# A change to a kernel

A Trainium2 kernel in raw Bass. Each change is traced through the code before it is run; then its result is given, and at the end why.

## The inputs

From the reference program:

~~~python
kernel_name = 'mk_adaln_d1_jaxref_r8_d32ec3'
_drawn_inputs = setup_inputs
def setup_inputs(seed: int=0):
    np.random.seed(seed)
    _w = jnp.asarray
    def _L0_attn_setup():
        import jax, jax.numpy as jnp
        import numpy as np
        DIM = 128
        NUM_HEADS = 16
        DIM_HEAD = 64
        INNER = NUM_HEADS * DIM_HEAD
        def rotate_half(t):
            x1, x2 = jnp.split(t, 2, axis=-1)
            return jnp.concatenate([-x2, x1], axis=-1)
        def rope_pos(n, d, dtype=jnp.float32):
            inv_freq = 1.0 / 10000.0 ** (jnp.arange(0, d, 2, dtype=jnp.float32) / d)
            freqs = jnp.arange(n, dtype=jnp.float32)[:, None] * inv_freq[None, :]
            return jnp.concatenate([freqs, freqs], axis=-1).astype(dtype)
        def apply_rope(pos, t):
            return t * jnp.cos(pos) + rotate_half(t) * jnp.sin(pos)
        key = jax.random.key(seed)
        k1, k2, k3, k4 = jax.random.split(key, 4)
        b, n = (2, 256)
        x = jax.random.normal(k1, (b, n, DIM), dtype=jnp.float32)
        s = DIM ** (-0.5)
        Wq = jax.random.normal(k2, (DIM, INNER), dtype=jnp.float32) * s
        Wkv = jax.random.normal(k3, (DIM, 2 * DIM_HEAD), dtype=jnp.float32) * s
        Wo = jax.random.normal(k4, (INNER, DIM), dtype=jnp.float32) * INNER ** (-0.5)
        return {'x': x, 'Wq': Wq, 'Wkv': Wkv, 'Wo': Wo}
    _L0_attn_in = _L0_attn_setup()
    def _L0_ffn_setup():
        import jax, jax.numpy as jnp
        import numpy as np
        TOP_K = 2
        N_EXPERTS = 8
        key = jax.random.key(seed)
        k1, k2, k3, k4 = jax.random.split(key, 4)
        B, C, L, O, E = (8, 512, 128, 128, N_EXPERTS)
        scale = 1.0 / np.sqrt(L)
        return {'x': jax.random.normal(k1, (B, C, L), dtype=jnp.float32), 'gate_w': jax.random.normal(k2, (E, L), dtype=jnp.float32) * scale, 'expert_w': jax.random.normal(k3, (E, O, L), dtype=jnp.float32) * scale, 'expert_b': jax.random.normal(k4, (E, O), dtype=jnp.float32) * scale}
    _L0_ffn_in = _L0_ffn_setup()
    _L0_c = _w((lambda *s: np.random.randn(*s).astype(np.float32) * 0.05)(2, 128))
    _L0_wmod = _w((lambda *s: np.random.randn(*s).astype(np.float32) * 0.05)(128, 6 * 128) * 128 ** (-0.5))
    _d = {'L0_attn_x': _L0_attn_in['x'], 'L0_attn_Wq': _L0_attn_in['Wq'], 'L0_attn_Wkv': _L0_attn_in['Wkv'], 'L0_attn_Wo': _L0_attn_in['Wo'], 'L0_ffn_gate_w': _L0_ffn_in['gate_w'], 'L0_ffn_expert_w': _L0_ffn_in['expert_w'], 'L0_ffn_expert_b': _L0_ffn_in['expert_b'], 'L0_c': _L0_c, 'L0_wmod': _L0_wmod}
    _x0 = _d['L0_attn_x']
    _d['L0_attn_x'] = jax.random.normal(jax.random.fold_in(jax.random.key(seed), 1), (2, 1024, 128), dtype=_x0.dtype)
    del _x0
    return _d
def setup_inputs(seed=0):
    import zlib
    import numpy as np
    out = dict(_drawn_inputs(seed))
    spreads = {}
    factors = {'L0_ffn_expert_b': 6.066}
    for name, (base, spread) in spreads.items():
        noise = np.random.default_rng([zlib.crc32(name.encode()), seed]).standard_normal(out[name].shape)
        drawn = base * np.exp(spread * noise) if base else spread * noise
        out[name] = jnp.asarray(drawn.astype(out[name].dtype))
    for name, factor in factors.items():
        out[name] = (out[name] * factor).astype(out[name].dtype)
    return out
~~~

## The kernel

This version passes the check below. Parts that the changes do not touch are left out, as marked.

~~~python
import numpy as np
import concourse.bass as bass
from concourse import mybir
from contextlib import ExitStack
B, N, DIM = 2, 1024, 128
HEADS, DH = 16, 64
HALF = DH // 2
EXPERTS, TOPK = 8, 2
T = 128
TILES = N // T
PAIRS = HEADS // 2
STEPS = PAIRS * B
TOTAL = TILES * STEPS
BANK = 512
# ... lines 15 to 17 left out
SA, CA, GA, SB, CB, GB = range(6)
# ... lines 19 to 21 left out
def uses(j):
    return 1 if blocks(j) <= 4 else 2
def stages(j, step):
    table = {
        0: [("kv", j + 1)],
        1: [("wo", j - 1), ("comb_T", j - 2)],
        8: [("norm1_T", j + 2), ("bias", j - 2)],
# ... lines 29 to 43 stand in the diff
        at_stage[name, t] = (a, b)
        a, b = a + FILLS[name][0], b + FILLS[name][1]
    for name, t in HEAD:
        stage(name, t)
    for j in range(TILES):
        for step in range(STEPS):
            at_step[j, step] = (a, b)
            a, b = a + uses(j), b + uses(j)
# ... lines 52 to 57 left out
RSTD = {(1, 0): 1, (1, 1): 2}
# ... lines 59 to 64 left out
def added(t, n):
    return n + (t * (STEPS + B) + B)
# ... lines 67 to 70 left out
        step, first = step
# ... lines 72 to 85 left out
def build(nc, x, wq, wkv, wo, gate, expert_w, expert_b, c_t, wmod,
# ... lines 87 to 90 left out
    with ctx:
        def sb(name, shape, dt=f32):
            return ctx.enter_context(nc.sbuf_tensor(name, shape, dt))
        def bank(name, shape):
            return ctx.enter_context(nc.psum_tensor(name, shape, f32))
        def sem(name):
            return ctx.enter_context(nc.semaphore(name))
# ... lines 98 to 103 left out
        eb_sb = sb("eb_sb", [EXPERTS, DIM])
        wmod_sb = sb("wmod_sb", [DIM, 6 * DIM])
        c_sb = sb("c_sb", [DIM, B])
        cosq_sb, sinq_sb, cosk_sb, sink_sb = (sb(n, [T, TILES, DH]) for n in ("cosq", "sinq", "cosk", "sink"))
        ident_sb = sb("ident_sb", [T, T])
        mask_sb = sb("mask_sb", [T, T])
        ident_r = sb("ident_r", [T, T], f32r)
# ... lines 111 to 116 stand in the diff
        silu_rows = sb("silu_rows", [DIM, B, T])
        mod_cols = sb("mod_cols", [DIM, 4, B])
        gates = sb("gates", [T, 2, B, DIM])
        gate_tmp = sb("gate_tmp", [T, 3, 2 * B * DIM])
        stats = sb("stats", [T, B, 6])
        mean_var = sb("mean_var", [T, B, 2])
        var_eps = sb("var_eps", [T, B])
        rstd = sb("rstd", [T, B])
# ... lines 125 to 139 left out
        wide_cos = sb("wide_cos", [T, 2, HEADS // 2, DH])
        wide_sin = sb("wide_sin", [T, 2, HEADS // 2, DH])
        q_split = sb("q_split", [T, 2, B, PAIRS, 2, 2, DH], f32r)
# ... lines 143 to 148 left out
        recips = [sb(f"recips{i}", [T, 2]) for i in range(B)]
        recip_rows = [sb(f"recip_rows{i}", [T, 2, DH]) for i in range(B)]
# ... lines 151 to 154 left out
        sorted_l = sb("sorted_l", [T, B, 8])
        neg_top = sb("neg_top", [T, B])
        e_sorted = sb("e_sorted", [T, B, 8])
        e_sum = sb("e_sum", [T, B])
# ... lines 159 to 169 left out
        S = [bank(f"S{h}", [T, N]) for h in range(2)]
        bankA = bank("bankA", [T, BANK])
        bankB = bank("bankB", [T, BANK])
        o_ps = bank("o_ps", [T, BANK])
        q_ps = bank("q_ps", [T, BANK])
        o_out, o_query, o_expert, o_recip = (o_ps[:, i * T:(i + 1) * T] for i in range(4))
        def last_bank(t, half, b):
            if t == TILES - 1:
                return S[b][:, half * BANK:(half + 1) * BANK]
            return (S[half][:, BANK:2 * BANK], (o_ps, q_ps)[half][:])[b]
        def halves_swapped(columns):
# ... lines 181 to 188 stand in the diff
        stats_ready = sem("stats_ready")
        rstd_ready = sem("rstd_ready")
        normed1_ready = sem("normed1_ready")
        normed2_ready = sem("normed2_ready")
        fullA, fullB = sem("fullA"), sem("fullB")
        freeA, freeB = sem("freeA"), sem("freeB")
        k_parts = sem("k_parts")
        k_ready = sem("k_ready")
        wide_parts, wide_sum, wide_high = sem("wide_parts"), sem("wide_sum"), sem("wide_high")
        wide_ready = sem("wide_ready")
# ... lines 199 to 210 left out
        recips_ready = sem("recips_ready")
        rows_ready = sem("rows_ready")
# ... lines 213 to 220 left out
        sorted_ready = sem("sorted_ready")
        router_exp = sem("router_exp")
        comb_ready = sem("comb_ready")
        y_added = sem("y_added")
# ... lines 225 to 230 left out
        def _(sp):
            x_v = x.rearrange("b (j p) d -> p b j d", p=T)
            for b in range(B):
                sp.dma_start(x_sb[:, b, 0:2, :], x_v[:, b, 0:2, :]).then_inc(loaded["x0"], 16)
            sp.dma_start(ident_sb[:], ident).then_inc(loaded["consts"], 16)
            sp.dma_start(wkv_sb[:], wkv).then_inc(loaded["w"], 16)
            sp.dma_start(wq_sb[:], wq).then_inc(loaded["w"], 16)
            sp.dma_start(cosq_sb[:], cos_q.rearrange("(j p) d -> p j d", p=T)).then_inc(loaded["tables"], 16)
            sp.dma_start(sinq_sb[:], sin_q.rearrange("(j p) d -> p j d", p=T)).then_inc(loaded["tables"], 16)
            for b in range(B):
                sp.dma_start(x_sb[:, b, 2:TILES, :], x_v[:, b, 2:TILES, :]).then_inc(loaded["x1"], 16)
            sp.dma_start(wo_sb[:], wo.rearrange("(h p) d -> p h d", p=2 * DH)).then_inc(loaded["late"], 16)
            sp.dma_start(we_sb[:], expert_w).then_inc(loaded["late"], 16)
            sp.dma_start(gate_sb[:], gate).then_inc(loaded["late"], 16)
            sp.dma_start(eb_sb[:], expert_b).then_inc(loaded["late"], 16)
            def feed(j, hp, b, s):
                if not (isinstance(s, int) and s < 2):
                    sp.wait_ge(q_turned, s - 1)
                sp.dma_start(q_feed[b][:].bitcast(f32).rearrange("p h d -> p (h d)"),
                             q_split[:, j % 2, b].bitcast(f32).rearrange("p n h s d -> p (n h s d)")
                             [:, bass.ds(hp * 4 * DH, 4 * DH)]).then_inc(q_fed[b], 16)
            def store(t):
                for b in range(B):
                    if t == TILES - 1:
                        sp.wait_ge(out_last, b + 1)
                    else:
                        sp.wait_ge(out_ready, B * t + b + 1)
                    sp.dma_start(out[b, t * T:(t + 1) * T, :], (y_last if t == TILES - 1 else out_sb)[b][:]).then_inc(stored, 16)
            for j in range(TILES):
                if j == 0:
                    sp.wait_ge(wide_ready, 2)
                else:
                    sp.wait_ge(q_ready, (j - 1) * STEPS + 2)
                for b in range(B):
                    feed(j, 0, b, j * STEPS + b)
                if j >= 1:
                    sp.wait_ge(q_ready, (j - 1) * STEPS + PAIRS)
                with sp.Fori(1, PAIRS // 2) as hp:
                    for b in range(B):
                        feed(j, hp, b, hp * 2 + (j * STEPS + b))
                if j == 0:
# ... lines 272 to 289 stand in the diff
                    pe.wait_ge(qT_ready, s)
                turned = q_ps[:].bitcast(f32r)
                nc.tensor.transpose(turned[:, 0:T], q_feed[b][:, 0, :], ident_r[:])
                nc.tensor.transpose(turned[:, T:2 * T], q_feed[b][:, 1, :], ident_r[:]).then_inc(q_turned, 1)
            def qk(j, s, b, h):
                if h == 0:
                    pe.wait_ge(qT_ready, s + 1)
                if not (isinstance(s, int) and s < 1):
                    pe.wait_ge(probs[h], s)
                width = blocks(j) * T
                at, pieces = score_chunks(j)
                for c0, c1 in pieces:
                    nc.tensor.matmul(S[h][:, at + c0:at + c1], qT[b][:, h, :], k_stack[:, 0, b, c0:c1],
                                     start=True, stop=False)
                    nc.tensor.matmul(S[h][:, at + c0:at + c1], qT[b][:, h, :], k_stack[:, 1, b, c0:c1],
                                     start=False, stop=(c1 < width))
                nc.tensor.matmul(S[h][:, at + width - T:at + width], ident_bf[:], mask_bf[:],
                                 start=False, stop=True).then_inc(scores[h], 1)
# ... lines 308 to 321 left out
            def product_read(j, step):
                if isinstance(step, int) and step == 0:
                    if j >= 3:
                        pe.wait_ge(y_added, added(j - 3, STEPS))
                elif j >= 2:
                    pe.wait_ge(y_added, step + added(j - 2, 0))
# ... lines 328 to 342 left out
            def pv(j, s, step, b):
                pe.wait_ge(rows_ready, s + 1)
                nc.tensor.transpose(o_recip, recip_rows[b][:].rearrange("p h d -> p (h d)"), ident_sb[:])
                a_count, b_count = bank_counts(j, step)
                pe.wait_ge(freeA, a_count + uses(j))
                pe.wait_ge(freeB, b_count + uses(j))
# ... lines 349 to 355 left out
            def stage(name, t):
# ... lines 357 to 363 left out
                elif name == "kv":
                    pe.wait_ge(freeA, AT_STAGE["norm1_T", t][0] + 1)
# ... lines 366 to 369 left out
                    last.then_inc(fullB, 1)
# ... lines 371 to 385 left out
                elif name == "wo":
                    pe.wait_ge(o_free, (t + 1) * STEPS)
# ... lines 388 to 393 left out
                elif name == "norm2_T":
# ... lines 395 to 398 left out
                    last.then_inc(fullB, 1)
                elif name == "router":
                    nb_ = AT_STAGE["norm2_T", t][1]
                    pe.wait_ge(freeB, nb_ + 1)
# ... lines 403 to 407 left out
                elif name == "comb_T":
# ... lines 409 to 412 left out
                    last.then_inc(fullB, 1)
                elif name == "bias":
                    pe.wait_ge(freeB, AT_STAGE["comb_T", t][1] + 1)
# ... lines 416 to 432 left out
            def one_step(j, step, at, hp, b, prev, nxt):
# ... lines 434 to 436 left out
                for h in range(2):
# ... lines 438 to 440 left out
                    if h == 0 and isinstance(s, int) and s == TOTAL - 1:
                        last_projection(0, 0, PAIRS - 1)
                side_work(j, s, step, hp, b, prev is None)
                if prev is not None:
                    pv(prev[0], s - 1, prev[1], 1 - b)
            pe.wait_ge(silu_ready, 1)
            for n, m in enumerate((SA, CA, SB, CB)):
# ... lines 448 to 469 stand in the diff
                        with pe.Fori(step[0] // 2, step[1] // 2) as hp:
                            for b in range(B):
                                at = hp * 2 + b
                                one_step(j, at, (at, step[0]), hp, b, (j, (at - 1, step[0])), j)
                        continue
                    prev = (j, step - 1) if step else ((j - 1, STEPS - 1) if j else None)
                    nxt = j if step < STEPS - 1 else (j + 1 if j + 1 < TILES else None)
                    if step == STEPS - 1 and nxt is not None:
                        pe.wait_ge(freeA, AT_STAGE["k_T", nxt][0] + 1)
                    one_step(j, step, step, step // 2, step % 2, prev, nxt)
                    if step == 0 and j == 1:
                        pe.wait_ge(loaded["late"], 64)
# ... lines 482 to 486 left out
            pe.wait_ge(y_added, added(TILES - 3, STEPS))
# ... lines 488 to 502 left out
            stage(*TAIL[4])
            stage(*TAIL[5])
        @block.scalar
# ... lines 506 to 514 stand in the diff
            def keep_probs(j, s, at, b, h):
                a, _ = bank_counts(j, at)
                if uses(j) == 1 and h == 1:
# ... lines 518 to 520 left out
                if not (isinstance(s, int) and s < 2):
                    act.wait_ge(o_full, s)
                nc.scalar.copy(PT[b][h][:, 0:cols], bankA[:, 0:cols]).then_inc(freeA, 1)
            def exponential(j, s, b, h, turned):
# ... lines 525 to 528 left out
                nc.scalar.activation(P[h][:, 0:width], S[h][:, at:at + width], ACT.Exp,
                                     bias=least[:, h:h + 1], scale=-1.0,
                                     accum_out=sums[b][:, h:h + 1]).then_inc(probs[h], 1)
            def one_step(j, step, at, b, nxt):
# ... lines 533 to 536 left out
                for h in range(2):
                    keep_probs(j, s, at, b, h)
                    if nxt is not None:
# ... lines 540 to 543 left out
                        if not (isinstance(s, int) and s < 1):
                            act.wait_ge(recips_ready, s)
                        exponential(nxt, s + 1, 1 - b, h, turned)
            def stage(name, t):
                a, b = AT_STAGE[name, t]
                if name == "norm1_T":
                    act.wait_ge(fullA, a + 1)
                    if t == 0:
                        act.wait_ge(freeA, 1)
                    for i in range(B):
                        last = nc.scalar.activation(h1T[:, t % 2, i, :], bankA[:, i * T:(i + 1) * T], ACT.Identity,
                                                    bias=mod_cols[:, 0, i:i + 1], scale=mod_cols[:, 1, i:i + 1])
                    last.then_inc(freeA, 1)
                elif name == "norm2_T":
                    act.wait_ge(fullB, b + 1)
                    for i in range(B):
# ... lines 560 to 586 stand in the diff
            turn_queries(0, 0)
            turn_queries(1, 1)
            for h in range(2):
                exponential(0, 0, 0, h, None)
            for j in range(TILES):
                for step in plan(j):
                    if isinstance(step, tuple):
                        with act.Fori(step[0] // 2, step[1] // 2) as hp:
                            for b in range(B):
                                one_step(j, hp * 2 + b, (hp * 2 + b, step[0]), b, j)
                        continue
                    nxt = j if step < STEPS - 1 else (j + 1 if j + 1 < TILES else None)
# ... lines 599 to 604 stand in the diff
        def _(dve):
            links = [0]
            def link(ins):
# ... lines 608 to 615 left out
            def keep_probs(j, s, at, b, h):
                _, bc = bank_counts(j, at)
                if uses(j) == 1 and h == 0:
                    return
                first = 0 if uses(j) == 1 else 4
                cols = (blocks(j) - first) * T
                dve.wait_ge(fullB, bc + 1 if uses(j) == 1 else bc + (h + 1))
                if not (isinstance(s, int) and s < 2):
                    dve.wait_ge(o_full, s)
                nc.vector.tensor_copy(PT[b][h][:, first * T:first * T + cols], bankB[:, 0:cols]).then_inc(freeB, 1)
            def reciprocals(s, b):
                dve.wait_ge(probs[1], s + 1)
                if not (isinstance(s, int) and s < 2):
                    dve.wait_ge(rows_ready, s - 1)
                nc.vector.reciprocal(recips[b][:], sums[b][:]).then_inc(recips_ready, 1)
            def expert(j, step, hp, b):
                dve.wait_ge(y_added, step + (added(j - 2, 0) - 1))
# ... lines 633 to 638 stand in the diff
                    if nxt is not None:
                        smallest(nxt, s + 1, h)
                    keep_probs(j, s, at, b, h)
                    if h == 0 and before is not None:
                        expert(*before)
                reciprocals(s, b)
                outputs(j, step, s, hp, b, prev, prev_hp)
            def outputs(j, step, s, hp, b, prev, prev_hp):
                dve.wait_ge(o_full, s + 1)
                if prev is not None:
                    nc.vector.tensor_copy(recip_cols[:], o_recip).then_inc(cols_ready, 1)
                if j + 1 < TILES:
                    if not (isinstance(s, int) and s < 2):
                        dve.wait_ge(q_ready, s - 1)
                    rope(o_query, rope_cos[:, b], rope_sin[:, b], cosq_sb[:, j + 1, :], sinq_sb[:, j + 1, :], 2)\
                        .then_inc(rope_parts, 1)
                if prev is not None:
                    dve.wait_ge(cols_ready, s)
# ... lines 657 to 662 stand in the diff
                link(last)
                for i in range(B):
                    last = nc.vector.bn_aggr(mean_var_[:, i, :], stats_[:, i, :])
# ... lines 666 to 674 left out
            def norm1(t):
                if t < TILES:
                    dve.wait_ge(rstd_ready, RSTD[1, t])
                    if t >= 1:
                        dve.wait_ge(fullA, AT_STAGE["norm1_T", t - 1][0] + 1)
# ... lines 680 to 683 left out
            def norm2(t):
                dve.wait_ge(rstd_ready, RSTD[2, t])
                normalise(x_sb[:, :, t, :], normed2, mean_var2, rstd2, normed2_ready)
            def rope(columns, dst_cos, dst_sin, cos, sin, heads):
                nc.vector.tensor_tensor(dst_cos, columns.rearrange("p (h d) -> p h d", d=DH),
                                        cos.unsqueeze(1).to_broadcast([T, heads, DH]), ALU.mult)
# ... lines 690 to 695 stand in the diff
                    dve.wait_ge(fullB, b + 1)
                    kv = bankB[:, 0:B * 2 * DH].rearrange("p (b d) -> p b d", b=B)
                    nc.vector.tensor_copy(v_sb[:, :, t, :], kv[:, :, DH:2 * DH])
                    if t >= 1:
                        dve.wait_ge(k_ready, t)
                    for i in range(B):
                        last = rope(bankB[:, i * 2 * DH:i * 2 * DH + DH], k_cos[:, i:i + 1], k_sin[:, i:i + 1],
                                    cosk_sb[:, t, :], sink_sb[:, t, :], 1)
# ... lines 704 to 723 stand in the diff
                                            gates[:, 0], ALU.mult).then_inc(freeA, 1)
                elif name == "router":
# ... lines 726 to 732 left out
                    nc.vector.tensor_scalar(neg_top[:], sorted_l[:, :, 0], -1.0, None, ALU.mult).then_inc(sorted_ready, 1)
                    for i in range(B):
                        last = nc.vector.max_index(top_idx[:, i, :], sorted_l[:, i, :], logits[:, i, :])
                    link(last)
                    link(nc.vector.tensor_copy(top_idx_f[:], top_idx[:]))
                elif name == "comb_T":
                    dve.wait_ge(fullB, b + 1)
                    nc.vector.tensor_copy(combT[:], bankB[0:EXPERTS, 0:B * T].rearrange("p (b t) -> p b t", b=B))\
                        .then_inc(freeB, 1)
                elif name == "bias":
                    dve.wait_ge(fullA, a + 1)
                    if t < TILES - 2:
                        dve.wait_ge(y_added, added(t, PAIRS))
                        for i in range(B):
                            last = nc.vector.tensor_tensor(y[i][:], y[i][:], bankA[:, i * DIM:(i + 1) * DIM], ALU.add)
                    else:
                        for i in range(B):
                            last = nc.vector.tensor_copy(y[i][:], bankA[:, i * DIM:(i + 1) * DIM])
# ... lines 751 to 768 left out
                        ins.then_inc(summed, 1)
            def gate_y(t, i):
# ... lines 771 to 777 stand in the diff
                                             e_rec[:].unsqueeze(2).to_broadcast([T, B, TOPK]), ALU.mult))
                for i in range(B):
                    for k in range(TOPK):
# ... lines 781 to 786 stand in the diff
                nc.vector.tensor_tensor(comb[t % 2][:], comb_k[:, :, 0, :], comb_k[:, :, 1, :], ALU.add).then_inc(comb_ready, 1)
                dve.wait_ge(comb_ready, t + 1)
            dve.wait_ge(loaded["x0"], 16 * B)
# ... lines 790 to 794 left out
            nc.vector.tensor_copy(silu_rows[:], silu[:, 2, :].unsqueeze(2).to_broadcast([DIM, B, T])).then_inc(silu_ready, 1)
            norm1(0)
            dve.wait_ge(fullA, 1)
# ... lines 798 to 810 stand in the diff
            def gate_rows():
                g = gate_tmp[:, 2, :]
                link(nc.vector.tensor_scalar(gate_tmp[:, 0, :], g, -1.0, None, ALU.mult))
                link(nc.vector.tensor_tensor(gate_tmp[:, 1, :], g, gate_tmp[:, 0, :], ALU.max))
                nc.vector.tensor_scalar(gate_tmp[:, 1, :], gate_tmp[:, 1, :], 0.25, None, ALU.max)
                link(nc.vector.tensor_scalar(gate_tmp[:, 0, :], g, 0.0, 2.0, ALU.is_ge, ALU.mult))
                link(nc.vector.tensor_scalar(gate_tmp[:, 0, :], gate_tmp[:, 0, :], -1.0, None, ALU.add))
                link(nc.vector.tensor_tensor(gates[:].rearrange("p g b d -> p (g b d)"), gate_tmp[:, 0, :],
                                             gate_tmp[:, 1, :], ALU.mult))
            for j in range(TILES):
                for step in plan(j):
                    if isinstance(step, tuple):
# ... lines 823 to 829 stand in the diff
                                norm2_stats(j - 1)
                        continue
                    prev = j if step else (j - 1 if j else None)
# ... lines 833 to 843 stand in the diff
                            gate_y(j - 3, i)
                    if step == 0 and j >= 2:
# ... lines 846 to 861 stand in the diff
                gate_y(TILES - 3, i)
            def last_attention(i):
                tile_ = x_sb[:, i, TILES - 1, :]
                dve.wait_ge(wo_last, i + 1)
                nc.vector.tensor_tensor(attn[:, i, :], S[i][:, 0:DIM], gates[:, 0, i, :], ALU.mult)\
# ... lines 867 to 876 left out
            outputs(TILES - 1, STEPS, TOTAL, None, 0, TILES - 1, PAIRS - 1)
            last_attention(1)
            combine_weights(TILES - 2)
            norm2(TILES - 1)
            stage(*TAIL[0])
            stage(*TAIL[1])
# ... lines 883 to 888 stand in the diff
            for i in range(B):
                gate_y(TILES - 2, i)
            stage(*TAIL[4])
            sum_products(TILES - 1, 0, EXPERTS)
            dve.wait_ge(summed, summed_before(TILES, 0, 0))
            dve.wait_ge(fullA, AT_STAGE["bias", TILES - 1][0] + 1)
# ... lines 895 to 900 left out
        def _(pool):
# ... lines 902 to 906 left out
            def inverse_deviation(count, mean_var_, var_eps_, rstd_):
                pool.wait_ge(stats_ready, count)
                link(nc.gpsimd.tensor_scalar(var_eps_[:], mean_var_[:, :, 1], EPS, None, ALU.add))
                nc.gpsimd.tensor_tensor(rstd_[:], var_eps_[:], minus_half[:], ALU.pow).then_inc(rstd_ready, 1)
            def keys(t):
                pool.wait_ge(freeB, AT_STAGE["kv", t][1] + 1)
                if t >= 1:
                    pool.wait_ge(fullA, AT_STAGE["k_T", t - 1][0] + 1)
# ... lines 915 to 917 left out
                nc.gpsimd.tensor_tensor(k_split[:, :, 1, :], k_cos[:], k_split[:, :, 0, :].bitcast(f32),
                                        ALU.subtract).then_inc(k_ready, 1)
            def wide_queries(c):
                for i in range(B):
                    a, b = AT_STAGE[("q_first", "q_second")[c], 0]
                    pool.wait_ge((freeA, freeB)[i], (a, b)[i] + 1)
                    nc.gpsimd.tensor_tensor(wide_cos[:, i], wide_cos[:, i], wide_sin[:, i], ALU.add).then_inc(wide_sum, 1)
            def query_pair(j, step, hp, b):
# ... lines 926 to 930 left out
                nc.gpsimd.tensor_copy(pair[:, :, :, 0, :], rope_cos[:, b].unsqueeze(1)).then_inc(rope_high, 1)
                pool.wait_ge(rope_high, n)
                nc.gpsimd.tensor_tensor(pair[:, :, :, 1, :], rope_cos[:, b].unsqueeze(1),
                                        pair[:, :, :, 0, :].bitcast(f32), ALU.subtract).then_inc(q_ready, 1)
            def rows(s, b):
                pool.wait_ge(recips_ready, s + 1)
                if not (isinstance(s, int) and s < 2):
                    pool.wait_ge(o_full, s)
                nc.gpsimd.tensor_tensor(recip_rows[b][:], recips[b][:].unsqueeze(2).to_broadcast([T, 2, DH]),
                                        ones[:], ALU.mult).then_inc(rows_ready, 1)
# ... lines 941 to 943 left out
            def result(t, i):
                pool.wait_ge(y_ready, B * t + i + 1)
# ... lines 946 to 952 stand in the diff
            inverse_deviation(RSTD[1, 0], mean_var, var_eps, rstd)
# ... lines 954 to 960 stand in the diff
                for step in plan(j):
                    if isinstance(step, tuple):
                        with pool.Fori(step[0] // 2, step[1] // 2) as hp:
                            for b in range(B):
                                rows(hp * 2 + (j * STEPS + b), b)
                                if j + 1 < TILES:
# ... lines 967 to 985 stand in the diff
            for i in range(B):
                result(TILES - 2, i)
def rope_tables():
    inv_freq = (1.0 / np.power(np.float32(10000.0), np.arange(0, DH, 2, dtype=np.float32) / np.float32(DH))).astype(np.float32)
# ... lines 990 to 994 left out
def kernel(L0_attn_x, L0_attn_Wq, L0_attn_Wkv, L0_attn_Wo, L0_ffn_gate_w, L0_ffn_expert_w, L0_ffn_expert_b,
# ... lines 996 to 998 left out
    cos_q, sin_q, cos_k, sin_k = rope_tables()
    later = np.arange(T)[None, :] > np.arange(T)[:, None]
# ... lines 1001 to 1017 left out
~~~

## The check

Each version is built for the chip and then run in the instruction-level simulator with its race detector on. The run must end, and the outputs must be finite and agree with the reference within bounds. A version can fail by a data race, a semaphore race, a deadlock, NaN or inf, wrong values, a read of memory that it has not written, or a refusal by the build. The simulator fills memory that was never written with NaN and refuses most reads of bytes that still belong to an earlier tile.

## Change 1, to the kernel above

~~~diff
--- before.py
+++ after.py
@@ -29,15 +29,17 @@
         9: [("norm2_T", j - 1), ("k_T", j + 1)],
         14: [("router", j - 1)],
     }
+    if j == 0:
+        table[0] = [("q_second", 0), ("kv", 1)]
     return [(name, t) for name, t in table.get(step, []) if 0 <= t < TILES]
-HEAD = [("norm1_T", 0), ("kv", 0), ("q_first", 0), ("q_second", 0), ("k_T", 0), ("norm1_T", 1)]
+HEAD = [("norm1_T", 0), ("kv", 0), ("q_first", 0), ("k_T", 0), ("norm1_T", 1)]
 TAIL = [("comb_T", TILES - 2), ("bias", TILES - 2), ("norm2_T", TILES - 1), ("router", TILES - 1),
         ("comb_T", TILES - 1), ("bias", TILES - 1)]
 FILLS = {"norm1_T": (1, 0), "kv": (0, 1), "q_first": (1, 1), "q_second": (1, 1), "k_T": (1, 0),
          "wo": (1, 0), "norm2_T": (0, 1), "router": (1, 0), "comb_T": (0, 1),
          "bias": (1, 0)}
 def ledger():
-    a, b = 1, 1
+    a, b = 1, 0
     at_step, at_stage = {}, {}
     def stage(name, t):
         nonlocal a, b
@@ -111,6 +113,7 @@
         ident_bf = sb("ident_bf", [T, T], bf16)
         mask_bf = sb("mask_bf", [T, T], bf16)
         minus_half = sb("minus_half", [T, B])
+        warm = sb("warm", [T, B])
         ones = sb("ones", [T, 2, DH])
         iota_sb = sb("iota_sb", [T, EXPERTS])
         silu = sb("silu", [DIM, 3, B])
@@ -181,8 +184,11 @@
             (pitch, parts), (_, n) = columns.ap
             return bass.AP(tensor=columns.tensor, offset=columns.offset + HALF,
                            ap=[[pitch, parts], [DH, n // DH], [-HALF, 2], [1, HALF]])
-        loaded = {n: sem(f"loaded_{n}") for n in ("x0", "x1", "mod", "tables", "consts", "w", "late")}
+        loaded = {n: sem(f"loaded_{n}") for n in ("x0", "x1", "mod", "tables", "consts", "w", "by_pool", "late")}
+        gates_full = sem("gates_full")
+        gates_read = sem("gates_read")
         masks_ready = sem("masks_ready")
+        halves_ready = sem("halves_ready")
         consts_ready = sem("consts_ready")
         silu_exp = sem("silu_exp")
         silu_ready = sem("silu_ready")
@@ -272,18 +278,19 @@
                     sp.wait_ge(wide_ready, 4)
                 else:
                     sp.wait_ge(q_ready, j * STEPS)
-                if j >= 3:
-                    store(j - 3)
                 with sp.Fori(PAIRS // 2, PAIRS) as hp:
                     for b in range(B):
                         feed(j, hp, b, hp * 2 + (j * STEPS + b))
+                if j >= 3:
+                    store(j - 3)
             for t in range(TILES - 3, TILES):
                 store(t)
             sp.wait_ge(stored, 16 * B * TILES)
         @block.tensor
         def _(pe):
             def fill(free, count):
-                pe.wait_ge(free, count)
+                if not (isinstance(count, int) and count < 1):
+                    pe.wait_ge(free, count)
             def queries(s, b):
                 pe.wait_ge(q_fed[b], s * 8 + (16 - 8 * b))
                 if not (isinstance(s, int) and s < 1):
@@ -448,22 +455,25 @@
                 last = nc.tensor.matmul(bankA[:, n * B:(n + 1) * B], wmod_sb[:, m * DIM:(m + 1) * DIM],
                                         silu[:, 2, :], start=True, stop=True)
             last.then_inc(fullA, 1)
-            for n, m in enumerate((GA, GB)):
-                for i in range(B):
-                    last = nc.tensor.matmul(bankB[:, (n * B + i) * DIM:(n * B + i + 1) * DIM], silu_rows[:, i, :],
-                                            wmod_sb[:, m * DIM:(m + 1) * DIM], start=True, stop=True)
-            last.then_inc(fullB, 1)
-            pe.wait_ge(loaded["consts"], 32)
+            pe.wait_ge(loaded["consts"], 16)
             pe.wait_ge(loaded["w"], 32)
             for name, t in HEAD:
                 stage(name, t)
+                if name == "q_first":
+                    for n, m in enumerate((GA, GB)):
+                        for i in range(B):
+                            last = nc.tensor.matmul(S[1][:, (n * B + i) * DIM:(n * B + i + 1) * DIM],
+                                                    silu_rows[:, i, :], wmod_sb[:, m * DIM:(m + 1) * DIM],
+                                                    start=True, stop=True)
+                    last.then_inc(gates_full, 1)
             queries(0, 0)
             queries(1, 1)
             ka, kb = AT_STAGE["k_T", 0]
             pe.wait_ge(freeA, ka + 1)
             pe.wait_ge(masks_ready, 1)
-            for h in range(2):
-                qk(0, 0, 0, h)
+            qk(0, 0, 0, 0)
+            pe.wait_ge(gates_read, 1)
+            qk(0, 0, 0, 1)
             for j in range(TILES):
                 for step in plan(j):
                     if isinstance(step, tuple):
@@ -506,9 +516,6 @@
         def _(act):
             act.dma_start(c_sb[:], c_t).then_inc(loaded["mod"], 16)
             act.dma_start(wmod_sb[:], wmod).then_inc(loaded["mod"], 16)
-            act.dma_start(mask_sb[:], mask).then_inc(loaded["consts"], 16)
-            act.dma_start(cosk_sb[:], cos_k.rearrange("(j p) d -> p j d", p=T)).then_inc(loaded["tables"], 16)
-            act.dma_start(sink_sb[:], sin_k.rearrange("(j p) d -> p j d", p=T)).then_inc(loaded["tables"], 16)
             def turn_queries(s, b):
                 act.wait_ge(q_turned, s + 1)
                 nc.scalar.copy(qT[b][:].rearrange("p h t -> p (h t)"), q_ps[:, 0:2 * T]).then_inc(qT_ready, 1)
@@ -560,27 +567,31 @@
                         last = nc.scalar.activation(h2T[:, t % 2, i, :], bankB[:, i * T:(i + 1) * T], ACT.Identity,
                                                     bias=mod_cols[:, 2, i:i + 1], scale=mod_cols[:, 3, i:i + 1])
                     last.then_inc(freeB, 1)
-                elif name in ("q_first", "q_second"):
-                    c = int(name == "q_second")
-                    for i in range(B):
-                        act.wait_ge(wide_sum, 2 * c + i + 1)
-                        nc.scalar.copy(q_split[:, 0, i, 4 * c:4 * c + 4, :, 0, :].rearrange("p n h d -> p (n h) d"),
-                                       wide_cos[:, i]).then_inc(wide_high, 1)
+                elif name == "q_first":
+                    wide_highs(0)
+                elif name == "router":
+                    act.wait_ge(sorted_ready, t + 1)
+                    for i in range(B):
+                        last = nc.scalar.activation(e_sorted[:, i, :], sorted_l[:, i, :], ACT.Exp,
+                                                    bias=neg_top[:, i:i + 1], accum_out=e_sum[:, i:i + 1])
+                    last.then_inc(router_exp, 1)
                 elif name == "k_T":
                     act.wait_ge(fullA, a + 1)
                     nc.scalar.copy(k_stack[:, :, :, t * T:(t + 1) * T],
                                    bankA[:].rearrange("p (s b t) -> p s b t", s=2, b=B)).then_inc(freeA, 1)
-                elif name == "router":
-                    act.wait_ge(sorted_ready, t + 1)
-                    for i in range(B):
-                        last = nc.scalar.activation(e_sorted[:, i, :], sorted_l[:, i, :], ACT.Exp,
-                                                    bias=neg_top[:, i:i + 1], accum_out=e_sum[:, i:i + 1])
-                    last.then_inc(router_exp, 1)
+            def wide_highs(c):
+                for i in range(B):
+                    act.wait_ge(wide_sum, 2 * c + i + 1)
+                    nc.scalar.copy(q_split[:, 0, i, 4 * c:4 * c + 4, :, 0, :].rearrange("p n h d -> p (n h) d"),
+                                   wide_cos[:, i]).then_inc(wide_high, 1)
+            act.wait_ge(halves_ready, 1)
+            nc.scalar.activation(warm[:], minus_half[:], ACT.Exp)
             act.wait_ge(loaded["mod"], 32)
             nc.scalar.activation(silu[:, 0, :], c_sb[:], ACT.Exp, scale=-1.0).then_inc(silu_exp, 1)
-            act.wait_ge(loaded["consts"], 32)
+            act.wait_ge(loaded["consts"], 16)
             nc.scalar.copy(ident_bf[:], ident_sb[:])
             nc.scalar.copy(ident_r[:], ident_sb[:])
+            act.wait_ge(loaded["by_pool"], 48)
             nc.scalar.copy(mask_bf[:], mask_sb[:]).then_inc(masks_ready, 1)
             for name, t in HEAD:
                 stage(name, t)
@@ -599,6 +610,8 @@
                     one_step(j, step, step, step % 2, nxt)
                     for name, t in stages(j, step):
                         stage(name, t)
+                    if step == 1 and j == 0:
+                        wide_highs(1)
             for name, t in TAIL:
                 stage(name, t)
         @block.vector
@@ -633,6 +646,8 @@
                 nc.vector.scalar_tensor_tensor(out=y[b][:], in0=o_expert, scalar=comb[j % 2][:, b, bass.ds(hp, 1)],
                                                in1=y[b][:], op0=ALU.mult, op1=ALU.add).then_inc(y_added, 1)
                 dve.wait_ge(y_added, step + added(j - 2, 0))
+            def later(j):
+                return uses(j) == 2
             def one_step(j, step, at, hp, b, nxt, prev, prev_hp, before):
                 s = step + j * STEPS
                 for h in range(2):
@@ -657,6 +672,8 @@
                     nc.vector.tensor_tensor(oT[prev % 2][:, 1 - b].rearrange("p h t -> p (h t)")
                                             [:, bass.ds(prev_hp * T, T)],
                                             o_out, recip_cols[:], ALU.mult).then_inc(o_free, 1)
+                if 2 <= j < TILES and not later(j) and not (isinstance(step, int) and step == 0):
+                    expert(j, step, hp, b)
             def norm_stats(tiles, stats_, mean_var_):
                 for i in range(B):
                     last = nc.vector.bn_stats(stats_[:, i, :], tiles[:, i, :])
@@ -690,6 +707,12 @@
                 return nc.vector.tensor_tensor(
                     dst_sin.rearrange("p h (x d) -> p h x d", x=2), halves_swapped(columns),
                     sin.rearrange("p (x d) -> p x d", x=2).unsqueeze(1).to_broadcast([T, heads, 2, HALF]), ALU.mult)
+            def wide_low(c, i):
+                dve.wait_ge(wide_high, 2 * c + i + 1)
+                heads = q_split[:, 0, i, 4 * c:4 * c + 4]
+                nc.vector.tensor_tensor(heads[:, :, :, 1, :].rearrange("p n h d -> p (n h) d"), wide_cos[:, i],
+                                        heads[:, :, :, 0, :].rearrange("p n h d -> p (n h) d").bitcast(f32),
+                                        ALU.subtract).then_inc(wide_ready, 1)
             def stage(name, t):
                 a, b = AT_STAGE[name, t]
                 if name == "kv":
@@ -704,20 +727,15 @@
                     last.then_inc(freeB, 1)
                 elif name in ("q_first", "q_second"):
                     c = int(name == "q_second")
-                    def low(i):
-                        dve.wait_ge(wide_high, 2 * c + i + 1)
-                        heads = q_split[:, 0, i, 4 * c:4 * c + 4]
-                        nc.vector.tensor_tensor(heads[:, :, :, 1, :].rearrange("p n h d -> p (n h) d"), wide_cos[:, i],
-                                                heads[:, :, :, 0, :].rearrange("p n h d -> p (n h) d").bitcast(f32),
-                                                ALU.subtract).then_inc(wide_ready, 1)
                     for i, (bank_, full, free, count) in enumerate(((bankA, fullA, freeA, a), (bankB, fullB, freeB, b))):
                         dve.wait_ge(full, count + 1)
                         if c == 1:
                             dve.wait_ge(wide_ready, i + 1)
                         rope(bank_[:], wide_cos[:, i], wide_sin[:, i], cosq_sb[:, 0, :], sinq_sb[:, 0, :], 8)\
                             .then_inc(free, 1)
-                    for i in range(B):
-                        low(i)
+                    if c == 0:
+                        for i in range(B):
+                            wide_low(0, i)
                 elif name == "wo":
                     dve.wait_ge(fullA, a + 1)
                     nc.vector.tensor_tensor(attn[:], bankA[:, 0:B * DIM].rearrange("p (b d) -> p b d", b=B),
@@ -771,7 +789,7 @@
                 if t >= 1:
                     dve.wait_ge(out_ready, B * (t - 1) + i + 1)
                 nc.vector.tensor_tensor(y_gated[i][:], y[i][:], gates[:, 1, i, :], ALU.mult).then_inc(y_ready, 1)
-            def combine_weights(t):
+            def top_weights(t):
                 dve.wait_ge(router_exp, t + 1)
                 link(nc.vector.reciprocal(e_rec[:], e_sum[:]))
                 link(nc.vector.tensor_tensor(top_w[:], e_sorted[:, :, 0:TOPK],
@@ -781,6 +799,7 @@
                         last = nc.vector.tensor_scalar(comb_k[:, i, k, :], iota_sb[:], top_idx_f[:, i, k:k + 1],
                                                        top_w[:, i, k:k + 1], ALU.is_equal, ALU.mult)
                 link(last)
+            def combine_weights(t):
                 if t >= 2:
                     dve.wait_ge(y_ready, B * (t - 1))
                     dve.wait_ge(fullB, AT_STAGE["comb_T", t - 2][1] + 1)
@@ -798,13 +817,14 @@
             cols = bankA[:, 0:4 * B].rearrange("p (m b) -> p m b", b=B)
             nc.vector.tensor_copy(mod_cols[:, 0:4:2, :], cols[:, 0:4:2, :])
             nc.vector.tensor_scalar_add(mod_cols[:, 1:4:2, :], cols[:, 1:4:2, :], 1.0).then_inc(freeA, 1)
-            dve.wait_ge(fullB, 1)
-            nc.vector.tensor_copy(gate_tmp[:, 2, :], bankB[:]).then_inc(freeB, 1)
-            dve.wait_ge(loaded["tables"], 64)
+            dve.wait_ge(loaded["tables"], 32)
+            dve.wait_ge(loaded["by_pool"], 48)
             norm1_stats(1)
             for name, t in HEAD:
                 if (name, t) == ("norm1_T", 1):
                     norm1(1)
+                    dve.wait_ge(gates_full, 1)
+                    nc.vector.tensor_copy(gate_tmp[:, 2, :], S[1][:, 0:BANK]).then_inc(gates_read, 1)
                 stage(name, t)
             for h in range(2):
                 smallest(0, 0, h)
@@ -823,7 +843,7 @@
                         with dve.Fori(step[0] // 2, step[1] // 2) as hp:
                             for b in range(B):
                                 one_step(j, hp * 2 + b, (hp * 2 + b, step[0]), hp, b, j, j, hp - (1 - b),
-                                         (j, hp * 2 + (b - 1), hp - (1 - b), 1 - b) if j >= 2 else None)
+                                         (j, hp * 2 + (b - 1), hp - (1 - b), 1 - b) if later(j) else None)
                         if step[1] == 8:
                             norm1(j + 2)
                             if j >= 1:
@@ -833,11 +853,14 @@
                     prev_hp = (step - 1) // 2 if step else PAIRS - 1
                     nxt = j if step < STEPS - 1 else (j + 1 if j + 1 < TILES else None)
                     before = None
-                    if step and j >= 2:
+                    if step and later(j):
                         before = (j, step - 1, (step - 1) // 2, 1 - step % 2)
-                    elif j >= 3:
+                    elif not step and j and later(j - 1):
                         before = (j - 1, STEPS - 1, PAIRS - 1, 1)
                     one_step(j, step, step, step // 2, step % 2, nxt, prev, prev_hp, before)
+                    if step == 0:
+                        for name, t in stages(j, step):
+                            stage(name, t)
                     if step == 0 and j >= 3:
                         dve.wait_ge(y_added, added(j - 3, STEPS))
                         for i in range(B):
@@ -846,16 +869,24 @@
                         combine_weights(j - 2)
                         for i in range(B):
                             nc.vector.memset(y[i][:], 0.0).then_inc(y_added, 1)
+                        if not later(j):
+                            expert(j, 0, 0, 0)
                     if step == 0 and j == 0:
                         gate_rows()
                         dve.wait_ge(loaded["x1"], 16 * B)
                         dve.wait_ge(consts_ready, 1)
                     if step == 8 and j >= 1:
                         norm2(j - 1)
-                    for name, t in stages(j, step):
-                        stage(name, t)
-                    if step == 0:
+                    if step:
+                        for name, t in stages(j, step):
+                            stage(name, t)
+                    if step == 1:
                         norm1_stats(j + 2)
+                    if step == 1 and j == 0:
+                        for i in range(B):
+                            wide_low(1, i)
+                    if step == STEPS - 1 and j >= 1:
+                        top_weights(j - 1)
             expert(TILES - 1, STEPS - 1, PAIRS - 1, 1)
             dve.wait_ge(y_added, added(TILES - 3, STEPS))
             for i in range(B):
@@ -883,6 +914,7 @@
             sum_products(TILES - 2, 0, 4)
             stage(*TAIL[3])
             sum_products(TILES - 2, 4, 6)
+            top_weights(TILES - 1)
             combine_weights(TILES - 1)
             sum_products(TILES - 2, 6, EXPERTS)
             dve.wait_ge(summed, summed_before(TILES - 1, 0, 0))
@@ -946,7 +978,11 @@
                 if t >= 1:
                     pool.wait_ge(stored, 16 * B * t)
                 nc.gpsimd.tensor_tensor(out_sb[i][:], y_gated[i][:], x_sb[:, i, t, :], ALU.add).then_inc(out_ready, 1)
-            nc.gpsimd.memset(minus_half[:], -0.5)
+            pool.dma_start(mask_sb[:], mask).then_inc(loaded["by_pool"], 16)
+            pool.dma_start(cosk_sb[:], cos_k.rearrange("(j p) d -> p j d", p=T)).then_inc(loaded["by_pool"], 16)
+            pool.dma_start(sink_sb[:], sin_k.rearrange("(j p) d -> p j d", p=T)).then_inc(loaded["by_pool"], 16)
+            nc.gpsimd.memset(minus_half[:], -0.5).then_inc(halves_ready, 1)
+            pool.wait_ge(halves_ready, 1)
             link(nc.gpsimd.memset(ones[:], 1.0))
             nc.gpsimd.iota(iota_sb[:], pattern=[[1, EXPERTS]], base=0, channel_multiplier=0,
                            allow_small_or_imprecise_dtypes=True).then_inc(consts_ready, 1)
@@ -954,7 +990,6 @@
             inverse_deviation(RSTD[1, 1], mean_var, var_eps, rstd)
             keys(0)
             wide_queries(0)
-            wide_queries(1)
             for j in range(TILES):
                 if 1 <= j < TILES - 1:
                     pool.wait_ge(q_turned, j * STEPS)
@@ -967,19 +1002,21 @@
                                     query_pair(j, hp * 2 + b, hp, b)
                         if step[1] == 8 and j >= 1:
                             inverse_deviation(RSTD[2, j - 1], mean_var2, var_eps2, rstd2)
+                        if step[1] == 8 and j >= 3:
+                            for i in range(B):
+                                result(j - 3, i)
                         continue
                     rows(j * STEPS + step, step % 2)
                     if j + 1 < TILES:
                         query_pair(j, step, step // 2, step % 2)
+                    if step == 0 and j == 0:
+                        wide_queries(1)
                     if step == 0 and j + 1 < TILES:
                         keys(j + 1)
-                    if step == 0 and j + 2 < TILES:
-                        inverse_deviation(RSTD[1, j + 2], mean_var, var_eps, rstd)
                     if step == 1 and j >= 1:
                         residual(j - 1)
-                    if step == 0 and j >= 3:
-                        for i in range(B):
-                            result(j - 3, i)
+                    if step == 1 and j + 2 < TILES:
+                        inverse_deviation(RSTD[1, j + 2], mean_var, var_eps, rstd)
             for i in range(B):
                 result(TILES - 3, i)
             inverse_deviation(RSTD[2, TILES - 1], mean_var2, var_eps2, rstd2)
~~~

### Trace

1. Hunks, in order.
- `stages`: for j=0, step 0 becomes `[("q_second", 0), ("kv", 1)]`. `HEAD` loses q_second. The ledger starts at a, b = 1, 0.
- New `warm` [T, B] tile. New semaphores `by_pool`, `gates_full`, `gates_read`, `halves_ready`.
- SP: `store(j - 3)` moves behind the second feed loop.
- PE: `fill` skips a count of 0. The gate matmuls go to S[1] columns 0:512 after q_first. `consts` waits for 16.
- ACT: three loads leave its queue, `wide_highs` is split out, and a warm-up Exp is added.
- DVE: `later(j)`. Experts of tiles that are not later run at the end of `outputs`. `wide_low` is split out, `combine_weights` splits into `top_weights` plus the rest, step 0 stages come earlier, and `norm1_stats` moves to step 1.
- Pool: three loads, `halves_ready`, `wide_queries(1)` in step 0, `result` after the loop ending at 8, `inverse_deviation(RSTD[1, j + 2])` at step 1.

2. Ledger. HEAD from (1,0): norm1_T 0 at (1,0), kv 0 at (2,0), q_first at (2,1), k_T 0 at (3,2), norm1_T 1 at (4,2), leaving (5,2). The old gate fill of bankB with its `freeB` increment is gone, which matches b=0. kv 0 would fill at count 0, hence the skip. If step 0 is charged before its stages (those ledger lines are left out), it takes (6,3), q_second sits at (6,3) and kv 1 at (7,4).

3. Gates in S[1]. Could scores overwrite them? PE issues `pe.wait_ge(gates_read, 1)` before `qk(0, 0, 0, 1)`, and DVE increments that on its copy. `gate_rows` reads `gate_tmp[:, 2, :]` later on DVE. The scores of S[1] come only after `gates_read`, so the minimum over those scores puts the copy behind a completed semaphore. Settled by the `gates_read` wait.

4. Startup loads. `ident` is now the only `consts` load: 16. `tables` keeps cosq and sinq: 32. mask, cosk and sink give `by_pool` 48, and ACT (before `mask_bf`) and DVE (before the k rope) both wait for the full 48. `warm` reads `minus_half` after `halves_ready`, and nothing reads `warm`. No unwritten byte is read.

5. q_second at step 0. DVE waits `wide_ready` ≥ i+1 before overwriting `wide_cos`, so the first halves are consumed. Pool `wide_queries(1)` waits on `freeA`/`freeB` from that rope. ACT `wide_highs(1)` waits `wide_sum` 3 and 4. DVE `wide_low(1, i)` waits `wide_high` 3 and 4. Does anything cycle? Pool reaches `wide_queries(1)` after `query_pair(0, 0, ...)`, whose rope DVE issued earlier in `outputs`. kv 1 needs `k_ready` 1, from `keys(0)` before the loop. SP needs `wide_ready` 4 only before feeding pair 4, well after step 1. No cycle.

6. Norm statistics. DVE `norm1_stats(j + 2)` and Pool's matching call both move to step 1 and stay ahead of `RSTD[2, j - 1]` after the loop, so the order of `rstd_ready` counts stands.

7. Stores. Pool `result(j - 3)` after step 7 waits `stored` 32*(j-3), filled by `store(j - 4)` at the end of the previous tile. SP stores behind its last feed of the tile, after `out_ready`. `gate_y(j - 3)` needs only results of tile j-4, a tile earlier. This holds together.

8. `top_weights(j - 1)` at step 15 waits `router_exp` j, given at step 14. `comb_k` was last read by `combine_weights(j - 2)` at step 0, which ends with `dve.wait_ge(comb_ready, t + 1)`. The tail has `top_weights(TILES - 1)` before its combine. Closed.

9. Experts, tile 2. With `uses` 1 for at most 4 blocks, tile 2 is not later if `blocks` grows by one per tile, as the S widths suggest. The two memsets bring `y_added` to 2. Expert 0 runs after them and waits for 1 (y[0]'s memset). In general expert n waits `step + (added(j - 2, 0) - 1)` = n+1 before, increments to n+3, and then waits `step + added(j - 2, 0)` = n+2. That last wait covers expert n-1 and not expert n. Experts alternate between y[0] and y[1], so n+1 does cover the previous write of the same y by a memset or an expert. PE at step n+1 waits `step + added(j - 2, 0)` = n+3, covering the PSUM read of expert n.

10. Hand-over to tile 3 and tile 4. Tile 2 ends at 2+16 = 18, equal to `added(0, STEPS)`. For j=4, step 0, `later(3)` is false, so no expert is repeated. For j=5, `later(4)` gives expert 15 of tile 4. Counts agree.

11. Is any other reader of `y` placed by expert count? The bias stage at step 8, tile j, t = j-2: `dve.wait_ge(y_added, added(t, PAIRS))`, then `tensor_tensor(y[i][:], y[i][:], bankA...)`. For j=2, t=0, the wait is for 8+0+2 = 10: memsets and experts 0 to 7. In the old order step 8 ran expert 7 through `before`, so 10 was the last one issued. Now `one_step(2, 8, ...)` ends in `outputs` with `expert(2, 8, 4, 0)`: it reads and writes y[0] and takes `y_added` to 11. Its trailing wait is 8+2 = 10. The bias wait is again 10.

12. Does another line order expert 8 before the bias add on y[0]? Between them stand `norm2(1)`, with a wait on `rstd_ready` from Pool (its input was ready before step 8), and `fullA` from PE. PE's bias matmul waits on `freeB` of comb_T and on bankA being free, through ACT's norm1_T copy. None of these depends on expert 8; PE waits for 11 only at step 9. The body of `normalise` is left out; its printed call ends in `normed2_ready`, for PE. So y[0] is read and rewritten by a DVE instruction that never waited for the earlier write. The Trainium skill's Vector engine page says the DRAIN does not make a same-engine read after write safe and a semaphore is needed; an intervening op hid it on the chip, but that supplies no semaphore order. Tile 3, t=1, repeats it: wait 28, expert 8 makes 29.

13. Tiles from 4 on run expert 7 via `before` at step 8, so the count is exact there. The fault is confined to tiles 2 and 3.

14. Weighing. The startup, store and weight moves close. The expert move leaves the bias wait one increment short on y[0], in every schedule, with no printed line repairing it; an unseen wait in `normalise` is the only doubt. The forecast is that the race detector reports an unordered pair on y[0] at tile 2, step 8.

Verdict before the run: it fails with a data race (chance of passing: 19 in 100).

### Result

The version failed with a data race.

~~~text
RaceCondition: Single-core race (core 0)
READ(y0) without proper synchronization with prior op WRITE(y0) which is DVE instruction #441, but this READ is only synchronized with DVE instructions through #437.
Prior Instruction I-8328 : DVE TensorScalarPtr wait:S[y_added]>=9 out=[dt.float32@y0_set:[[128, 128], [1, 128]]] in=[dt.float32@o_ps_set+256:[[512, 128], [1, 128]], dt.float32@comb0_set+4:[[16, 128], [1, 1]], dt.float32@y0_set:[[128, 128], [1, 128]]] op0=AluOpType.mult reverse0=False op1=AluOpType.add reverse1=False apply_transpose=False is_tensor_scalar_addr=False is_scalar_tensor_tensor=True is_tensor_tensor_scan=False negate_second_output=False  update:S[y_added]++1
Current Instruction I-8335 : DVE TensorTensor wait:S[y_added]>=10 out=[dt.float32@y0_set:[[128, 128], [1, 128]]] in=[dt.float32@y0_set:[[128, 128], [1, 128]], dt.float32@bankA_set:[[512, 128], [1, 128]]] op=AluOpType.add 
~~~

## Trying a fix

Step 12 of the trace found this fault. The prior write is expert 8 of tile 2 (`y_added` >= 9); the current read is the bias add on `y0` (`y_added` >= 10). The repair must count expert 8, giving 11, and 29 on tile 3, but leave later tiles unchanged.

~~~diff
--- before.py
+++ after.py
@@ -761,5 +761,5 @@
                     dve.wait_ge(fullA, a + 1)
                     if t < TILES - 2:
-                        dve.wait_ge(y_added, added(t, PAIRS))
+                        dve.wait_ge(y_added, added(t, PAIRS if later(t + 2) else PAIRS + 1))
                         for i in range(B):
                             last = nc.vector.tensor_tensor(y[i][:], y[i][:], bankA[:, i * DIM:(i + 1) * DIM], ALU.add)
~~~

The bias add on tiles 2 and 3 now waits for 11 and 29, the counts that expert 8 reaches. That expert is issued before the stage, so the wait cannot block itself; later tiles still wait for expert 7. Expert 9 now follows the bias add at the end of its step, no earlier than expert 8 did before the change. The risk left is a second fault in tiles 3 to 7 or the tail, which the run had not reached. Chance of passing: 80 in 100.

The patched version passed the check.

The run confirms that waits of 11 and 29 satisfy the check through tiles 3 to 7 and the tail; the patched version was not run on a chip. The patch cures the fault for the check and keeps the moved experts. It adds only that the bias add waits for expert 8 to complete. Another place is the trailing wait in `expert`, raised by one where `later(j)` is false; no run tested that.

## Why change 1 failed

The rule comes from the message: a Vector read must be ordered by a wait or an explicit drain after an earlier Vector write of the same bytes.

In the kernel before the change, step 8 ran expert 7 through `before`, so the bias line's `added(t, PAIRS)` named the last increment issued. That equality protected the add.

Chip, not run: the Trainium skill's Vector engine page tells of stale same-engine reads between consecutive operations, and one intervening operation removed them. `norm2(j - 1)` stands between these two, so no harm to the result follows there.

On a chip. Only the checker objects to this; by the code and the pages no harm to the result on a chip follows (not run).

The trace in hindsight. The forecast was right. Steps 11 and 12 decided it and hold.

Step 9 took `blocks` from the widths of S, step 2 the order of left-out ledger lines, and step 12 left the body of `normalise` open. The result settles that no wait there ordered expert 8 before the add, and that tile 2 takes the moved expert. The failing run stopped at tile 2, so it never showed tile 3's repeat; the patched version asks for 29 there and passes.

To carry over. When an accumulation step moves ahead of another reader of its buffer, check that the wait before that reader counts the last earlier write of the bytes it reads, also in stages the change leaves untouched. A later increment that belongs to another buffer need not be counted: expert n waits for expert n-2, the last expert before it on its own `y`.
